# A change to a kernel

A Trainium2 kernel in raw Bass. Each change is traced through the code before it is run; then its result is given, and at the end why.

## The inputs

From the reference program:

~~~python
kernel_name = 'mk_xattn_seq_d1_seqx_r2_432b35'
~~~

The reference program's inputs, by name, type and shape:

~~~text
x: float32 [16, 256, 512]
ctx_1024: float32 [16, 256, 512]
fside_BxSx2_0: float32 [16, 256, 2]
fside_BxS2x2_0: float32 [16, 256, 2]
mask_BxS2_bf1: bool [16, 256]
L0_xattn_q_norm_g: float32 [512]
L0_xattn_q_norm_b: float32 [512]
L0_xattn_kv_norm_g: float32 [512]
L0_xattn_kv_norm_b: float32 [512]
L0_xattn_in_proj_w: float32 [1536, 512]
L0_xattn_in_proj_b: float32 [1536]
L0_xattn_out_proj_w: float32 [512, 512]
L0_xattn_out_proj_b: float32 [512]
L0_xattn_spatial_scale: float32 [16]
L0_xattn_spatial_offset: float32 [16]
L0_xattn_mlp_norm_g: float32 [512]
L0_xattn_mlp_norm_b: float32 [512]
L0_xattn_mlp_w1: float32 [2048, 512]
L0_xattn_mlp_b1: float32 [2048]
L0_xattn_mlp_w2: float32 [512, 2048]
L0_xattn_mlp_b2: float32 [512]
~~~

## The kernel

This version passes the check below. Parts that the changes do not touch are left out, as marked.

~~~python
import itertools
import math
from contextlib import ExitStack
import concourse.bass as bass
from concourse import mybir
F32 = mybir.dt.float32
F16 = mybir.dt.float16
BF16 = mybir.dt.bfloat16
U8 = mybir.dt.uint8
ALU = mybir.AluOpType
ACT = mybir.ActivationFunctionType
AX = mybir.AxisListType
P = 128
LN_EPS = 1e-05
TINY = 1e-20
HI, LO = 0, 1
# ... lines 17 to 25 left out
    def wait_ge(self, sem, value):
        if value > self.reached.get(id(sem), 0):
            self.reached[id(sem)] = value
            self.engine.wait_ge(sem, value)
def due(slot, first, every, count):
    k, rest = divmod(slot - first, every)
    return (k,) if rest == 0 and 0 <= k < count else ()
def build_block(nc, x, ctx, tok_xy, q_xy, mask, w_qkv, w_o, w_1, w_2, cols, b_o, b_2, sp_scale, sp_offset, out, w2_dram):
    B, L, D = x.shape
    T = ctx.shape[1]
    H = sp_scale.shape[1]
    HD = D // H
    FF = w_1.shape[1]
    KT = D // P
    LC, TC = L // P, T // P
    HG, HPG = H // 4, 4
    MT = FF // P
# ... lines 43 to 48 left out
    with es:
        ARENA, ARENA_END = 16512, 229344
        at, top = {}, [ARENA]
        def sb(name, shape, dt, off=None):
            size = mybir.dt.size(dt)
            for n in shape[1:]:
                size *= n
            if off is None:
                off = top[0]
                top[0] += (size + 31) // 32 * 32
                assert top[0] <= ARENA_END, (name, top[0])
            at[name] = off
            return nc.alloc_sbuf_tensor_at(name, shape, dt, offset=off)
        SOFT_RING, NAT_RING, PT_RING, STACK_RING, DIST_RING, X1_RING, U_RING, HID_RING, W2_RING = 6, 4, 9, 2, 2, 6, 2, 2, 3
# ... lines 63 to 84 left out
        w_sec = [sb(f"w_{n}", [P, 2, KT, D], F16) for n in "qkvo"]
        w_1_sb = sb("w_1", [P, 2, KT, FF], F16)
        w_2_sb = sb("w_2", [P, W2_RING, 2, D], F16)
        raw = sb("raw", [P, 4, D], F32)
        x1_n = sb("x1_n", [P, D], F32)
        x_nat = sb("x_nat", [P, 2, 2, D], F16)
        xT = sb("xT", [P, XT_RING, 2, 2 * KT, P], F16)
        w_2_last = sb("w_2_last", [P, CH, 2, D], F16, at["xT"])
        qk_parts = sb("qk_parts", [P, 3, 3, L], F16)
        stack = sb("stack", [P, STACK_RING, HPG, 2, L], F16)
        soft = sb("soft", [P, SOFT_RING, LC, T], F32)
# ... lines 96 to 101 stand in the diff
        attnT = sb("attnT", [P, 2, HG, L], F16)
        x1 = sb("x1", [P, X1_RING, D], F32)
        opening = [at["x1"] + (X1_RING - 1) * D * 4]
        def early(name, shape, dt):
            off = opening[0]
            opening[0] += (math.prod(shape[1:]) * mybir.dt.size(dt) + 31) // 32 * 32
            assert opening[0] <= at["x1"] + X1_RING * D * 4
# ... lines 109 to 150 left out
        ps_qk = bank("ps_qk")
        ps_vo = bank("ps_vo")
        ps_up = [bank("ps_up0"), bank("ps_up1")]
        ps_down = [bank("ps_down0"), bank("ps_down1")]
        def sem(name):
            return es.enter_context(nc.semaphore(name))
        def sems(name, count):
            return [sem(f"{name}{i}") for i in range(count)]
        DMA = 16
        G_Q, B_Q, G_KV, B_KV, B_IN, G_M, B_M, B_1 = 0, 4, 8, 12, 16, 28, 32, 36
        SEC_Q, SEC_K, SEC_V, SEC_O = range(4)
        ITEM, GROUP, BATCH = 1, HPG, H
# ... lines 163 to 179 left out
        LAST_CHUNK = B * N_CHUNKS - 1
        LAST_STEP = N_STEPS - CH
        HALF = D // 2
        FIRST_SLOT, LAST_SLOT = -32, DOWN + N_STEPS + 5
        s_cols, s_small, s_bo, s_b2, s_mask, s_id = [sem(n) for n in ("s_cols", "s_small", "s_bo", "s_b2", "s_mask", "s_id")]
        s_raw, s_st, s_ag, s_ve, s_rs, s_ap = sems("s_raw", 4), sem("s_st"), sem("s_ag"), sem("s_ve"), sem("s_rs"), sem("s_ap")
        s_xhi, s_xlo, s_xt = sem("s_xhi"), sem("s_xlo"), sems("s_xt", 4)
        s_qk, s_qkhi, s_qklo, s_stack = sem("s_qk"), sem("s_qkhi"), sem("s_qklo"), sems("s_stack", STACK_RING)
        s_v, s_vhi, s_vlo = sem("s_v"), sem("s_vhi"), sem("s_vlo")
# ... lines 189 to 192 left out
        s_pt, s_pv, s_ahi, s_alo = sems("s_pt", PT_RING), sem("s_pv"), sem("s_ahi"), sem("s_alo")
        s_res, s_xbo, s_o, s_x1, s_xb2 = sems("s_res", X1_RING), sem("s_xbo"), sem("s_o"), sem("s_x1"), sem("s_xb2")
        s_hst, s_hag, s_hve, s_hrs, s_hap = [sem(n) for n in ("s_hst", "s_hag", "s_hve", "s_hrs", "s_hap")]
        s_hhi, s_hlo, s_ht = sem("s_hhi"), sem("s_hlo"), sems("s_ht", 2)
        s_m1, s_u, s_gelu, s_hidhi, s_hidlo, s_m2, s_out = [
            sem(n) for n in ("s_m1", "s_u", "s_gelu", "s_hidhi", "s_hidlo", "s_m2", "s_out")]
        s_w2, s_store = sems("s_w2_", W2_RING), sems("s_store", X1_RING)
        s_w2l, s_last = sem("s_w2l"), sem("s_last")
        s_w, s_wk, s_wq, s_wc = sems("s_w", 2), sems("s_wk", KT), sems("s_wq", KT), [sems(f"s_wc{i}_", 2) for i in range(C_STAGES)]
        s_colsq, s_colsum, s_tot, s_mix, s_n2, s_pow, s_gs, s_cst = [
            sem(n) for n in ("s_colsq", "s_colsum", "s_tot", "s_mix", "s_n2", "s_pow", "s_gs", "s_cst")]
# ... lines 204 to 209 stand in the diff
        N_W, AT_W1, AT_W2 = 12, 4, 8
        BIAS_K, BIAS_Q, BIAS_V, BIAS_1 = 2, 4, 5, 6
# ... lines 212 to 223 stand in the diff
        def p_unit(run):
            return 1.0 if run < FIRST_RUNS else 1.0 / P_SCALE
        def attended(i):
            return i // HPG + 1 if i < FIRST else FIRST_HG + (i - FIRST) // RUN + 1
        def run_groups(run):
            first = 2 * run % HG
# ... lines 230 to 240 left out
        def n_qk(G, which):
            return 2 * G + which + 1
# ... lines 243 to 255 left out
        def v_ready(b, tt):
            return (s_vhi, n_half(b, tt)) if b < 2 else (s_vlo, n_half(b, tt) - FIRST_TILES)
        vo_uses = []
        for slot in range(FIRST_SLOT, LAST_SLOT):
# ... lines 260 to 262 left out
        def vo_bank(use):
            return ps_pv if use[0] == "o" and use[2] == 0 else ps_vo
        in_vo = [use for use in vo_uses if vo_bank(use) is ps_vo]
# ... lines 266 to 272 stand in the diff
            return v_ready(b, n)
        x_rows = x.rearrange("b (c p) d -> (b c) p d", p=P)
        c_rows = ctx.rearrange("b (c p) d -> (b c) p d", p=P)
        out_rows = out.rearrange("b (c p) d -> (b c) p d", p=P)
        ps_bias = {SEC_K: ps_down[0], SEC_Q: ps_down[1], SEC_V: ps_pv}
        ROWS = 32 * (KT - 1) + 1
        ps_bias_1, ps_tot = ps_up[1], ps_up[0]
        MIX = {0: 0, 1: 1, 2: 0, 4: 2, 5: 2, 6: 2, 7: 2}
# ... lines 281 to 287 stand in the diff
        mask_kept = stack[97:97 + B, 0, 0, 0, :]
        def row_of(sec):
            return row_q if sec == SEC_Q else row_kv
        def bias_rows(bank):
            return bank[0:ROWS, 0:P]
        def bias_turned(bank, c):
            return bank[:, c * P:c * P + ROWS]
        def bias_columns(bank, c):
            return bank[:, c * P:(c + 1) * P].rearrange("p (q r) -> p q r", q=KT)[:, :, 0]
        def pair(which):
            return slice(2 * which, 2 * which + 2)
        def at_tile(slot, steady, *early):
            for b, slots in enumerate(early):
                yield from ((b, n) for n in range(4) if slot == slots[n])
            for n in range(4):
                for b in due(slot, steady[n] + BATCH * len(early), BATCH, B - len(early)):
                    yield b + len(early), n
# ... lines 305 to 310 left out
        def after_first(slot, steady, second):
            if slot == second:
# ... lines 313 to 318 stand in the diff
            return 1 - G % 2
# ... lines 320 to 326 stand in the diff
        def w_src(sec):
            src = w_o if sec == SEC_O else w_qkv[:, sec * D:(sec + 1) * D]
            return src.rearrange("(k p) n -> p k n", p=P)
# ... lines 330 to 359 left out
        def sync_program(engine):
            e, gate = engine, Gate(engine)
            def load_tile(b, n):
                gate.wait_ge(s_xlo, n_tile(b - 1, n))
                e.dma_start(raw[:, n, :], (c_rows if n < 2 else x_rows)[b * 2 + n % 2]).then_inc(s_raw[n], DMA)
            def load_coordinates(b):
                gate.wait_ge(s_sq, 4 * b)
                gate.wait_ge(s_ht[0], DMA * (b - 2))
                e.dma_start(tok_rows[:], tok_xy[b:b + 1].to_broadcast([P, 2, T])).then_inc(s_xy, DMA)
            def stack_copies(G):
                b, ring = G // HG, G % STACK_RING
# ... lines 371 to 384 stand in the diff
                    gate.wait_ge(s_pv, attended(i - PT_RING))
                src = p_nat[:, i % NAT_RING, :, :, :].rearrange("p w c t -> p (w c t)")
                e.dma_start_transpose(pT[:, i % PT_RING, :, :], src).then_inc(s_pt[i % PT_RING], DMA)
            def keep_mask():
                gate.wait_ge(s_mrow, 2)
                e.dma_start(mask_kept, mask_row[:]).then_inc(s_mkept, DMA)
            def x_turn(b, n):
                gate.wait_ge(s_xlo, n_tile(b, n))
                if n < 2:
                    gate.wait_ge(s_qk, n_qk(4 * (b - 2) + 3, 1))
# ... lines 395 to 401 stand in the diff
                gate.wait_ge(s_wlo, n_piece(4, 1))
                if b == 1:
                    for ring in range(2):
                        gate.wait_ge(s_w2st[ring], n_made((MT - 1 - ring) // W2_RING * W2_RING + ring))
                e.dma_start_transpose(hT[:, b % 2, tt, :, :], h_nat[:, tt, :, :].rearrange("p w d -> p (w d)")).then_inc(s_ht[tt], DMA)
            def load_residual(t):
                ring = t % X1_RING
                if t == 0:
                    gate.wait_ge(s_wlo, n_piece(3, 1))
                if t == 2:
                    gate.wait_ge(s_wlo, n_piece(6, KT - 1))
# ... lines 413 to 420 left out
            def load_w2(s):
                ring = s % W2_RING
# ... lines 423 to 453 left out
            def load_small():
                e.dma_start(scale_neg[:], sp_scale.to_broadcast([P, H])).then_inc(s_small, DMA)
                e.dma_start(offset_sb[:], sp_offset.to_broadcast([P, H])).then_inc(s_small, DMA)
                e.dma_start(q_neg[:], q_xy).then_inc(s_small, DMA)
            def load_mask():
                e.dma_start(mask_u8[:], mask).then_inc(s_mask, DMA)
            def load_out_bias():
                e.dma_start(b_o_sb[:], b_o.to_broadcast([P, D])).then_inc(s_bo, DMA)
            def load_mlp_bias():
                e.dma_start(b_2_sb[:], b_2.to_broadcast([P, D])).then_inc(s_b2, DMA)
# ... lines 464 to 469 stand in the diff
                for sec, at_slot in ((SEC_V, -25), (SEC_O, -14)):
                    if slot == at_slot:
# ... lines 472 to 485 stand in the diff
                    p_turn(FIRST + i)
                for b, n in at_tile(slot, (-18, -17, -9, -8), (-27, -26, -20, -19), (5, 6, 8, 9), (14, 15, 23, 24)):
# ... lines 488 to 494 stand in the diff
                if slot == DOWN - 2 + LAST_STEP - MT:
                    load_w2_last()
                for b, n in at_tile(slot, (-33, -32, -21, -20), (-32, -32, -30, -30), (-2, -1, 2, 3), (6, 7, 11, 12)):
# ... lines 498 to 500 left out
                for tt in range(LC):
                    for b in due(slot, 18 + tt, BATCH, B):
                        load_residual(2 * b + tt)
                    for b in due(slot, DOWN + MT + 2 + tt, BATCH, B):
# ... lines 505 to 515 left out
        def tensor_program(engine):
            e, gate = engine, Gate(engine)
            def weight_bias(sec):
# ... lines 519 to 522 left out
                for k in range(KT):
# ... lines 524 to 527 left out
                    for q in range(KT):
                        mm = e.matmul(ps_bias[sec][32 * q:32 * q + 1, 0:P], cols_sb[:, b_ln + k:b_ln + k + 1], w_stage[sec][:, k, q * P:(q + 1) * P],
# ... lines 530 to 535 left out
            def turn_bias_1():
                gate.wait_ge(s_row, ROW_1)
                for c in range(N_CHUNKS):
                    mm = e.transpose(bias_turned(ps_bias_1, c), rows_1[0:ROWS, c * P:(c + 1) * P], ident[0:ROWS, 0:ROWS])
                mm.then_inc(s_bturn)
            def w1_bias(c, k):
                gate.wait_ge(s_wc[STAGE_OF[c]][k // 2], n_staged(c))
                for q in range(KT):
                    mm = e.matmul(ps_bias_1[32 * q:32 * q + 1, c * P:(c + 1) * P], cols_sb[:, B_M + k:B_M + k + 1], staged(c, k)[:, q * P:(q + 1) * P],
                                  start=(k == 0), stop=(k == KT - 1))
                if k == KT - 1:
                    mm.then_inc(s_brow)
            def value_bias_out():
                gate.wait_ge(s_bcol, BIAS_V)
                gate.wait_ge(s_w[1], DMA)
                for k in range(KT):
                    mm = e.matmul(ps_pv[:], bias_v[:, k, :], w_stage[SEC_O][:, k, :], start=(k == 0), stop=(k == KT - 1))
                mm.then_inc(s_brow_o)
            def column_totals():
                gate.wait_ge(s_colsum, 1)
                gate.wait_ge(s_id, ID_ONES)
                e.matmul(ps_tot[:, 0:13], one[:].to_broadcast([P, P]), sums[:, 0:13], start=True, stop=True).then_inc(s_tot)
# ... lines 558 to 565 stand in the diff
                gate.wait_ge(s_mix, 4)
                gate.wait_ge(s_id, ID_EYE)
                for n in range(3):
                    mm = e.matmul(spread_of[:, n * P:(n + 1) * P], mix[:, n:n + 1].to_broadcast([P, P]), ident[:], start=True, stop=True)
                mm.then_inc(s_spread)
            def landed(w, k):
                if w < 2:
                    gate.wait_ge((s_wk if w == AT[SEC_K] else s_wq)[k], DMA)
                elif w < AT_W1:
                    gate.wait_ge(s_w[w - 2], DMA)
# ... lines 576 to 588 stand in the diff
                    for q in range(KT):
                        block = rows[:, q * P:(q + 1) * P]
                        mm = e.matmul(gram_of(w), block, block, start=(k == 0 and q == 0), stop=(k == KT - 1 and q == KT - 1))
                mm.then_inc(s_gram)
            def qk_project():
                for G in range(N_HG):
                    b, hg = divmod(G, HG)
# ... lines 596 to 607 stand in the diff
                                yield
            def vo_project():
                for use in vo_uses:
                    kind, b, tt = use
                    if kind == "v":
                        gate.wait_ge(s_xt[tt], DMA * (b + 1))
                        gate.wait_ge(s_wlo, AT[SEC_V] + 1)
                    else:
                        gate.wait_ge(s_alo, 2 * b + 2)
                        gate.wait_ge(s_wlo, AT[SEC_O] + 1)
                    gate.wait_ge(*vo_empty(use))
                    bank = vo_bank(use)
                    for k in range(KT):
                        for xp, wp in PASSES:
                            first, last = (k, xp, wp) == (0, 0, 0), (k, xp, wp) == (KT - 1,) + PASSES[-1]
                            if kind == "v":
                                mm = e.matmul(bank[:], xT_of(b, 0)[:, tt, xp * KT + k, :],
                                              w_sec[SEC_V][:, wp, k, :], start=first, stop=last)
                            else:
                                mm = e.matmul(bank[:], attnT[:, xp, k, tt * P:(tt + 1) * P],
# ... lines 628 to 631 left out
            def scores(i):
                ring, j = (i // 4) % STACK_RING, i % 4
# ... lines 634 to 636 left out
                for lc in range(LC):
                    mm = e.matmul(ps_s[:, lc * T:(lc + 1) * T], stack[0:97, ring, j, query, lc * P:(lc + 1) * P],
# ... lines 639 to 692 left out
            def mlp_down(s):
# ... lines 694 to 699 left out
                for tt in range(LC):
                    if m == 0:
                        gate.wait_ge(s_out, 2 * (b - 1) + tt + 1)
                    for hp, wp in PASSES:
                        left, first, last = hid[:, chunk % HID_RING, i, hp, tt * P:(tt + 1) * P], (m, hp, wp) == (0,) + PASSES[0], (m, hp, wp) == (MT - 1,) + PASSES[-1]
                        if 2 * b + tt == N_TILES - 1:
                            for part in range(2):
                                mm = e.matmul(last_banks[part][:, 0:HALF], left, w_2_sb[:, s % W2_RING, wp, part * HALF:(part + 1) * HALF], start=first, stop=last)
                        else:
                            mm = e.matmul(ps_down[tt][:], left, w_2_sb[:, s % W2_RING, wp, :], start=first, stop=last)
                mm.then_inc(s_m2)
            def mlp_down_last():
                gate.wait_ge(s_w2l, CH * DMA)
                for bank, tt, at_col in ((ps_down[0][:], 0, slice(0, D)), (last_banks[0][:, 0:HALF], 1, slice(0, HALF)), (last_banks[1][:, 0:HALF], 1, slice(HALF, D))):
                    for i in range(CH):
                        gate.wait_ge(s_hidlo, LAST_CHUNK + 1 + 2 * i // CH)
                        for hp, wp in PASSES:
                            mm = e.matmul(bank, hid[:, LAST_CHUNK % HID_RING, i, hp, tt * P:(tt + 1) * P], w_2_last[:, i, wp, at_col],
# ... lines 718 to 725 left out
            def keep_busy(bank, count):
                gate.wait_ge(s_wlo, AT[SEC_K] + 1)
                for _ in range(count):
                    e.matmul(bank[:], w_sec[SEC_K][:, HI, 0, 0:P], w_sec[SEC_K][:, HI, 0, :], start=True, stop=True)
# ... lines 730 to 732 left out
            qk, vo, vo_ready, o_left = qk_project(), vo_project(), 0, 0
            for slot in range(FIRST_SLOT, LAST_SLOT + 1):
# ... lines 735 to 741 stand in the diff
                    scores(slot + 1)
                for i in due(slot, 3, ITEM, FIRST):
                    turn(i)
                for sec, at_slot in ((SEC_K, -31), (SEC_Q, -29), (SEC_V, -3)):
                    if slot == at_slot:
# ... lines 747 to 804 left out
        def scalar_program(engine):
# ... lines 806 to 842 left out
            def qk_hi(G, which):
# ... lines 844 to 848 left out
                src, hi, _ = qk_of(G, which)
                twice = src.rearrange("p (o l) -> p o l", o=1).to_broadcast([P, 2, L])
                e.activation(hi, twice, ACT.Identity, bias=qk_bias(G, which)).then_inc(s_qkhi)
            def exps(i):
                ring = i % SOFT_RING
# ... lines 854 to 867 left out
                e.activation(pT_whole[:, i % PT_RING, :, :].rearrange("p c l -> p (c l)"), ps_down[i % 2][:], ACT.Copy).then_inc(s_whole)
            def attn_hi(run):
# ... lines 870 to 875 stand in the diff
                gate.wait_ge(s_bias, H * (b - DIST_RING + 1))
                gate.wait_ge(s_d2, b)
# ... lines 878 to 886 left out
            def up_out(s):
# ... lines 888 to 893 left out
                e.activation(u[:, chunk % U_RING, i, :], ps_up[s % 2][:, 0:L], ACT.Identity, scale=up_scale[:, chunk % N_CHUNKS:chunk % N_CHUNKS + 1],
                             bias=bias_1[:, s % MT:s % MT + 1]).then_inc(s_u)
# ... lines 896 to 901 left out
                tile = u[:, LAST_CHUNK % U_RING, half_chunk(part), :]
                e.activation(tile, tile, ACT.Gelu).then_inc(s_gelu)
# ... lines 904 to 909 stand in the diff
                    for G in due(slot, QK_PROJ + 2 * which + 1, GROUP, N_HG):
# ... lines 911 to 915 left out
                for i in due(slot, 4, ITEM, FIRST):
                    whole(i)
                for i in due(slot, 0, ITEM, N_ITEMS):
# ... lines 919 to 931 left out
                for sec, at_slot in ((SEC_K, -24), (SEC_Q, -24), (SEC_V, 0)):
                    if slot == at_slot:
# ... lines 934 to 936 left out
                for sec, at_slot in ((SEC_K, -25), (SEC_Q, -20), (SEC_V, -3)):
                    if slot == at_slot:
                        weight_hi(sec, range(KT))
                for half_of in due(slot, 1, ITEM, 2):
                    weight_hi(SEC_O, range(2 * half_of, 2 * half_of + 2))
# ... lines 942 to 954 stand in the diff
                for part in due(slot, UP + CH * LAST_CHUNK + 2, CH // 2, 2):
# ... lines 956 to 958 left out
        def vector_program(engine):
# ... lines 960 to 963 left out
            def mix_columns():
                gate.wait_ge(s_tot, 1)
                for n, (g, shift) in enumerate(((2, 3), (0, 1), (7, 8))):
                    e.scalar_tensor_tensor(out=mix[:, n:n + 1], in0=ps_tot[:, shift:shift + 1], scalar=1.0 / D, in1=sums[:, g:g + 1],
                                           op0=ALU.mult, op1=ALU.add).then_inc(s_mix)
                e.tensor_scalar(bias_d[:], ps_tot[:, 4:13], 1.0 / D, None, ALU.mult).then_inc(s_mix)
            def mix_largest():
                gate.wait_ge(s_spread, 1)
                e.tensor_reduce(mix_top[:], spread_of.rearrange("p (n q) -> p n q", n=3), AX.X, ALU.max).then_inc(s_top)
            def diagonal(w):
                gate.wait_ge(s_gram, w + 1)
                gate.wait_ge(s_id, ID_EYE)
                gate.wait_ge(s_wh, w)
# ... lines 977 to 983 stand in the diff
                    gate.wait_ge(s_mix, 4)
                    e.tensor_scalar(mine, square, bias_d[:, bias:bias + 1], TINY, ALU.add, ALU.max).then_inc(s_n2)
                else:
                    e.tensor_scalar(mine, square, TINY, None, ALU.max).then_inc(s_n2)
# ... lines 988 to 1055 left out
            def bias1_columns():
                gate.wait_ge(s_bturn, ROW_1)
                turned = ps_bias_1[:].rearrange("p (m r) -> p m r", m=MT)[:, :, 0]
                e.tensor_tensor(bias_1[:], turned, cols_sb[:, B_1:B_1 + MT], ALU.add).then_inc(s_bcol)
            def weight_lo(sec, pieces):
                for k in pieces:
                    gate.wait_ge(s_whi, n_hi(AT[sec], k))
                    scale = factor[:, 2:3] if sec == SEC_O else gain[:, sec, k:k + 1]
                    sub = e.scalar_tensor_tensor(out=w_sec[sec][:, LO, k, :], in0=w_stage[sec][:, k, :], scalar=scale,
# ... lines 1065 to 1070 stand in the diff
                if k >= KT // 2:
                    gate.wait_ge(s_brow_o, 1)
                e.scalar_tensor_tensor(out=w_1_sb[:, LO, k, c * D:(c + 1) * D], in0=staged(c, k), scalar=gain_1[:, c, k:k + 1],
                                       in1=w_1_sb[:, HI, k, c * D:(c + 1) * D], op0=ALU.mult, op1=ALU.subtract).then_inc(s_wlo)
            def w2_lo(s):
                c, m = divmod(s, CH)
                gate.wait_ge(s_whi, n_hi(AT_W2, s))
                e.scalar_tensor_tensor(out=w_2_made[s % W2_RING][:, LO, :], in0=staged(N_CHUNKS + c, m), scalar=w_2_scale[:, c:c + 1],
                                       in1=w_2_made[s % W2_RING][:, HI, :], op0=ALU.mult, op1=ALU.subtract).then_inc(s_wlo)
            def masks():
                gate.wait_ge(s_mask, DMA)
                e.tensor_scalar(mask_f32[:], mask_u8[:], 0.0, -3.0e38, ALU.is_equal, ALU.mult).then_inc(s_mrow)
                gate.wait_ge(s_mrow, 1)
                e.tensor_scalar(mask_row[:], mask_f32[:], 3.0e38, None, ALU.mult).then_inc(s_mrow)
            def norm_stats(b, n):
                gate.wait_ge(s_raw[n], DMA * (b + 1))
                gate.wait_ge(s_ag, n_tile(b - 1, n))
                e.bn_stats(stats[:, n, :], raw[:, n, :]).then_inc(s_st)
# ... lines 1089 to 1092 left out
            def norm_eps(b, which):
                gate.wait_ge(s_ag, n_tile(b, 2 * which + 1))
                gate.wait_ge(s_ap, n_tile(b - 1, 2 * which + 1))
                e.tensor_scalar(shift[:, pair(which)], mean_var[:, pair(which), 0], -1.0, None, ALU.mult)
# ... lines 1097 to 1103 stand in the diff
            def v_lo(b, tt):
                hi, lo = [v_parts[:, b % 2, tt, part, :] for part in (HI, LO)]
                gate.wait_ge(s_vhi, n_half(b, tt))
                e.tensor_tensor(lo, ps_vo[:], hi, ALU.subtract).then_inc(s_vlo)
            def qk_lo(G, which):
                gate.wait_ge(s_qkhi, n_qk(G, which))
                src, hi, lo = qk_of(G, which)
                e.scalar_tensor_tensor(out=lo, in0=src, scalar=qk_bias(G, which), in1=hi[:, 0, :], op0=ALU.add, op1=ALU.subtract).then_inc(s_qklo)
            def score_max(i):
                ring = i % SOFT_RING
# ... lines 1114 to 1130 left out
            def p_lo(i):
                nat, ring = i % NAT_RING, i % SOFT_RING
# ... lines 1133 to 1182 left out
            for slot in range(FIRST_SLOT, LAST_SLOT + 1):
# ... lines 1184 to 1201 left out
                for w in range(N_W):
                    if slot == DIAGONAL[w]:
                        diagonal(w)
                    if slot == NORM[w]:
# ... lines 1206 to 1222 stand in the diff
                if slot == 5:
                    bias_out()
# ... lines 1225 to 1229 left out
                for i in due(slot, 3 + FIRST, ITEM, SPLIT):
                    p_lo(FIRST + i)
                for which in range(2):
# ... lines 1233 to 1239 stand in the diff
                        attn_lo(run)
                for chunk in steps_at(slot, UP + CH + 1, CH, LAST_CHUNK):
                    hid_lo(chunk)
                for part in due(slot, UP + CH * LAST_CHUNK + 4, CH // 2, 2):
# ... lines 1244 to 1262 stand in the diff
                        if 0 <= slot < UP:
                            qk_lo(G, which)
# ... lines 1265 to 1271 left out
        def gpsimd_program(engine):
# ... lines 1273 to 1287 left out
            def norm_apply(b, n):
                gate.wait_ge(s_rs, n_pair(b, n // 2))
                e.tensor_scalar(raw[:, n, :], raw[:, n, :], shift[:, n:n + 1], rstd[:, n:n + 1], ALU.add, ALU.mult).then_inc(s_ap)
            def h_apply(b, tt):
                t = 2 * b + tt
                gate.wait_ge(s_hrs, t + 1)
                gate.wait_ge(s_hlo, t)
                gate.wait_ge(s_d2, min(b + 3, B))
# ... lines 1296 to 1306 stand in the diff
                if tt == 1:
                    gate.wait_ge(s_bturn, ROW_Q)
                e.tensor_scalar(h_nat[:, tt, HI, :], x1_n[:], 1.0, 1.0, ALU.mult, ALU.mult).then_inc(s_hhi)
# ... lines 1310 to 1313 left out
            def p_normalise(i):
                ring = i % SOFT_RING
# ... lines 1316 to 1319 left out
            def p_hi(i):
                nat, ring = i % NAT_RING, i % SOFT_RING
# ... lines 1322 to 1363 left out
            gate.wait_ge(s_id, ID_HALF)
            e.memset(fill, 1.0).then_inc(s_id)
            gate.wait_ge(s_id, ID_FILL)
            for ring in range(STACK_RING):
                e.memset(stack[96:97, ring, :, query_side(ring), :], 1.0).then_inc(s_id)
            gate.wait_ge(s_id, ID_STACK)
            e.memset(ident[:], 1.0).then_inc(s_id)
            gate.wait_ge(s_id, ID_EYE - 1)
            e.affine_select(ident[:], ident[:], pattern=[[-1, P]], compare_op=ALU.is_equal, fill=0.0, base=0, channel_multiplier=1).then_inc(s_id)
            for slot in range(FIRST_SLOT, LAST_SLOT + 1):
# ... lines 1374 to 1380 stand in the diff
                for b, n in at_tile(slot, (-27, -24, -16, -15), (-30, -29, -28, -25), (3, 4, 5, 6), (11, 12, 16, 17)):
                    norm_apply(b, n)
                for b, n in at_tile(slot, (-20, -19, -11, -10), (-30, -29, -28, -25), (3, 4, 6, 7), (12, 13, 21, 22)):
# ... lines 1384 to 1386 left out
                for i in due(slot, -2, ITEM, N_ITEMS):
                    bias_tile(i)
                for i in due(slot, 2, ITEM, N_ITEMS):
# ... lines 1390 to 1418 left out
def kernel(**inputs):
# ... lines 1420 to 1424 left out
    B, L, D = x.shape
# ... lines 1426 to 1453 left out
~~~

## The check

Each version is built for the chip and then run in the instruction-level simulator with its race detector on. The run must end, and the outputs must be finite and agree with the reference within bounds. A version can fail by a data race, a semaphore race, a deadlock, NaN or inf, wrong values, a read of memory that it has not written, or a refusal by the build. The simulator fills memory that was never written with NaN and refuses most reads of bytes that still belong to an earlier tile.

## Change 1, to the kernel above

~~~diff
--- before.py
+++ after.py
@@ -96,6 +96,7 @@
         p_nat = sb("p_nat", [P, NAT_RING, 2, LC, T], F16)
         pT = sb("pT", [P, PT_RING, 2 * LC * TC, P], F16)
         v_parts = sb("v_parts", [P, 2, TC, 2, D], F16)
+        x_first = sb("x_first", [P, 2, 2, D], F16, at["pT"])
         pT_whole = sb("pT_whole", [P, PT_RING, TC, L], F32, at["pT"])
         v_whole = sb("v_whole", [P, 2, TC, D], F32, at["v_parts"])
         dist = sb("dist", [P, DIST_RING, LC, T], F32)
@@ -204,6 +205,7 @@
         s_whi, s_wlo, s_w2st, s_invw, s_wh = sem("s_whi"), sem("s_wlo"), sems("s_w2st", W2_RING), sem("s_invw"), sem("s_wh")
         s_mkept, s_tv, s_brow, s_bcol, s_brow_o, s_bo_all = sem("s_mkept"), sem("s_tv"), sem("s_brow"), sem("s_bcol"), sem("s_brow_o"), sem("s_bo_all")
         s_row, s_bturn = sem("s_row"), sem("s_bturn")
+        s_wpart = {1: sem("s_wpart_k"), 0: sem("s_wpart_q")}
         s_gram, s_spread, s_top = sem("s_gram"), sem("s_spread"), sem("s_top")
         ID_ONES, ID_HALF, ID_FILL, ID_STACK, ID_EYE = 1, 3, 4, 6, 8
         AT = {SEC_K: 0, SEC_Q: 1, SEC_V: 2, SEC_O: 3}
@@ -212,12 +214,12 @@
         GS = list(itertools.accumulate((2, 4, 1, 2) + (1, 1, 1, 2) + (1, 1, 1, 1)))
         GS_ALL = GS[-1] + 2
         GAINED_Q = GS[0] + 2
-        CHUNK_AT = ((-6, -4), (-2, 0), (2, 4), (6, 8), (10, 12), (14, 16), (17, 19), (20, 22))
-        GRAM = (-31, -29, -6, -2, -2) + (2, 6, 10, 14, 18, 21, 24)
-        DIAGONAL = (-29, -26, -6, -1, -1) + (3, 7, 11, 15, 19, 22, 25)
-        TOTAL = (-30, -28, -4, -1, -1) + (4, 8, 12, 16, 20, 23, 26)
-        NORM = (-28, -25, -3, 0, 0) + (5, 9, 13, 17, 21, 24, 27)
-        GAIN = (-27, -24, -3, 1, 1) + (6, 10, 14, 18, 22, 25, 28)
+        CHUNK_AT = ((-3, -2), (0, 2), (4, 6), (8, 10), (11, 13), (15, 17), (18, 20), (21, 23))
+        GRAM = (-31, -29, -6, -2, 0, 3, 7, 11, 15, 19, 22, 25)
+        DIAGONAL = (-29, -26, -5, -1, 1, 4, 8, 12, 16, 20, 23, 26)
+        TOTAL = (-30, -28, -4, -1, 1, 5, 9, 13, 17, 21, 24, 27)
+        NORM = (-28, -25, -3, -1, 2, 6, 10, 14, 18, 22, 25, 28)
+        GAIN = (-27, -23, -3, 1, 3, 7, 11, 15, 19, 23, 26, 29)
         ROW_K, ROW_Q, ROW_V, ROW_1 = 1, 2, 3, 4
         def n_piece(n, k):
             return 4 + KT * n + k + 1
@@ -266,7 +268,7 @@
         vo_before = dict(zip(in_vo[1:], in_vo))
         def vo_empty(use):
             if use not in vo_before:
-                return s_vlo, 0
+                return s_qklo, n_qk(0, 1)
             kind, b, n = vo_before[use]
             if kind == "o":
                 return s_x1, n_half(b, n)
@@ -281,7 +283,7 @@
         BIASED = (0, 1, 2, 4, 5, 6, 7)
         spread_of = ps_up[1][:, 0:3 * P]
         def gram_of(w):
-            return (ps_up[1] if w == AT[SEC_O] else ps_tot)[:, P:2 * P]
+            return ps_tot[:, P:2 * P]
         def of_tensor(w):
             return slice(13 + w, 14 + w)
         fill = attnT[:, HI, 0:2, :]
@@ -313,6 +315,8 @@
                 yield 1
             for b in due(slot, steady + BATCH, BATCH, B - 2):
                 yield b + 2
+        def x_parts(b, n):
+            return (x_first if b == 0 and n >= 2 else x_nat)[:, n % 2, :, :]
         def xT_of(b, which):
             return xT[:, (2 * b + which) % XT_RING, :, :, :]
         def query_side(G):
@@ -320,7 +324,8 @@
         def qk_of(G, which):
             place = 1 if which else 2 * (G % 2)
             his = slice(1, 3) if which else slice(0, 2)
-            return ps_qk[:, which * L:(which + 1) * L], qk_parts[:, his, place, :], qk_parts[:, 0 if which else 2, place, :]
+            bank = ps_vo[:, 0:L] if (G, which) == (0, 1) else ps_qk[:, which * L:(which + 1) * L]
+            return bank, qk_parts[:, his, place, :], qk_parts[:, 0 if which else 2, place, :]
         def qk_bias(G, which):
             sec = SEC_Q if which else SEC_K
             return bias_qkv[:, sec * KT + G % HG:sec * KT + G % HG + 1]
@@ -371,14 +376,17 @@
                 gate.wait_ge(s_qklo, n_qk(G, 1))
                 gate.wait_ge(s_score, 4 * (G - STACK_RING) + 4)
                 gate.wait_ge(s_id, ID_STACK)
-                for j in range(HPG):
+                for j in range(HPG // 2 if G == 0 else HPG):
                     src = qk_parts[32 * j:32 * j + 32, :, G % 2:G % 2 + 2, :].rearrange("p r w l -> p r (w l)")
                     dst = stack[0:96, ring, j, :, :].rearrange("p w l -> p (w l)")
                     e.dma_start(dst, src).then_inc(s_stack[ring], DMA)
-                if G % HG < STACK_RING:
-                    gate.wait_ge(s_mkept, DMA)
-                    src = mask_kept[b:b + 1, :].rearrange("p (o t) -> p o t", o=1).to_broadcast([1, HPG, T])
-                    e.dma_start(stack[96:97, ring, :, 1 - query_side(G), :], src).then_inc(s_stack[ring], DMA)
+                if b > 0 and G % HG < STACK_RING:
+                    mask_copy(G)
+            def mask_copy(G):
+                b, ring = G // HG, G % STACK_RING
+                gate.wait_ge(s_mkept, DMA)
+                src = mask_kept[b:b + 1, :].rearrange("p (o t) -> p o t", o=1).to_broadcast([1, HPG, T])
+                e.dma_start(stack[96:97, ring, :, 1 - query_side(G), :], src).then_inc(s_stack[ring], DMA)
             def p_turn(i):
                 gate.wait_ge(s_plo, n_split(i))
                 if i >= PT_RING:
@@ -395,7 +403,7 @@
                 else:
                     gate.wait_ge(s_qk, n_qk(4 * (b - 1) + 3, 0))
                     gate.wait_ge(s_v, n_half(b - 1, 1))
-                e.dma_start_transpose(xT_of(b, n // 2)[:, n % 2, :, :], x_nat[:, n % 2, :, :].rearrange("p w d -> p (w d)")).then_inc(s_xt[n], DMA)
+                e.dma_start_transpose(xT_of(b, n // 2)[:, n % 2, :, :], x_parts(b, n).rearrange("p w d -> p (w d)")).then_inc(s_xt[n], DMA)
             def h_turn(b, tt):
                 gate.wait_ge(s_hlo, n_half(b, tt))
                 gate.wait_ge(s_m1, MT * (b - 1))
@@ -464,6 +472,8 @@
             for slot in range(FIRST_SLOT, LAST_SLOT + 1):
                 if slot == -32:
                     e.dma_start(cols_sb[:], cols).then_inc(s_cols, DMA)
+                if slot == -29:
+                    load_mask()
                 for sec, at_slot in ((SEC_K, -31), (SEC_Q, -29)):
                     if slot == at_slot:
                         load_quarters(sec)
@@ -472,14 +482,16 @@
                         load_weight(sec)
                 if slot == -28:
                     load_small()
-                    load_mask()
                     load_coordinates(0)
                 if slot == 0:
                     load_out_bias()
                 if slot == 6:
                     load_mlp_bias()
-                if slot == -4:
+                if slot == -19:
                     keep_mask()
+                if slot == -13:
+                    for ring in range(STACK_RING):
+                        mask_copy(ring)
                 for G in due(slot, QK_PROJ + 4, GROUP, N_HG):
                     stack_copies(G)
                 for i in due(slot, 4 + FIRST, ITEM, SPLIT):
@@ -488,7 +500,7 @@
                     x_turn(b, n)
                 for b, tt in of_batch(slot, behind(H_APPLY, 2)):
                     h_turn(b, tt)
-                for s in due(slot, 20, ITEM, MT):
+                for s in due(slot, 21, ITEM, MT):
                     store_w2(s)
                 for s in due(slot, DOWN - 2, ITEM, LAST_STEP):
                     load_w2(s)
@@ -558,8 +570,8 @@
             def total(w):
                 gate.wait_ge(s_mix, 4)
                 gate.wait_ge(s_top, 1)
-                gate.wait_ge(s_n2, AT[SEC_O] if w == AT_W1 else w)
-                gate.wait_ge(s_wh, w + 1 if w != AT[SEC_O] else w + 2)
+                gate.wait_ge(s_n2, w)
+                gate.wait_ge(s_wh, w + 1)
                 factors = (mix_top[:, MIX[w]:MIX[w] + 1] if w in MIX else one[:]).to_broadcast([P, P])
                 e.matmul(ps_tot[:, of_tensor(w)], factors, ssq[:, w:w + 1], start=True, stop=True).then_inc(s_tot)
             def mix_spread():
@@ -576,13 +588,8 @@
                 else:
                     gate.wait_ge(s_wc[STAGE_OF[w - AT_W1]][k // 2], n_staged(w - AT_W1))
             def gram(w):
-                if w == AT[SEC_O]:
-                    gate.wait_ge(s_top, 1)
-                elif w == AT_W1:
-                    gate.wait_ge(s_n2, w - 1)
-                else:
-                    gate.wait_ge(s_n2, w)
-                    gate.wait_ge(s_wh, w)
+                gate.wait_ge(s_n2, w)
+                gate.wait_ge(s_wh, w)
                 for k in range(KT):
                     landed(w, k)
                     rows = upper_halves(w, k)
@@ -596,12 +603,18 @@
                     for which, sec in ((0, SEC_K), (1, SEC_Q)):
                         for tt in range(LC):
                             gate.wait_ge(s_xt[2 * which + tt], DMA * (b + 1))
-                        gate.wait_ge(s_qklo, n_qk(G, which) - 1)
-                        gate.wait_ge(s_wlo, AT[sec] + 1)
+                        if (G, which) != (0, 1):
+                            gate.wait_ge(s_qklo, n_qk(G, which) - 1)
+                        if G > 0:
+                            gate.wait_ge(s_wlo, AT[sec] + 1)
                         for k in range(KT):
+                            if G == 0 and k < KT - 1:
+                                gate.wait_ge(s_wpart[sec], k + 1)
+                            elif G == 0:
+                                gate.wait_ge(s_wlo, AT[sec] + 1)
                             for wp, xp in PASSES:
                                 last = (k, wp, xp) == (KT - 1,) + PASSES[-1]
-                                mm = e.matmul(ps_qk[:, which * L:(which + 1) * L], w_sec[sec][:, wp, k, hg * P:(hg + 1) * P],
+                                mm = e.matmul(qk_of(G, which)[0], w_sec[sec][:, wp, k, hg * P:(hg + 1) * P],
                                               xT_of(b, which)[:, :, xp * KT + k, :], start=(k, wp, xp) == (0, 0, 0), stop=last)
                                 if last:
                                     mm.then_inc(s_qk)
@@ -735,7 +748,7 @@
                 if slot == -32:
                     warm(10, ps_down[0], ps_down[1])
                     column_totals()
-                for at_slot, count in ((-30, 1), (-28, 1), (-8, 8), (-6, 6)):
+                for at_slot, count in ((-30, 1), (-28, 1), (-8, 8), (-6, 2)):
                     if slot == at_slot:
                         warm(count, ps_pv)
                 if -1 <= slot < UP:
@@ -870,6 +883,12 @@
                 gate.wait_ge(s_pv, attended(RUN * run + RUN - 1))
                 gate.wait_ge(s_o, n_half(2 * run // HG - 1, 1))
                 e.activation(attnT[:, HI, run_groups(run), :], run_bank(), ACT.Copy, scale=p_unit(run)).then_inc(s_ahi)
+            def stack_rest():
+                gate.wait_ge(s_qklo, n_qk(0, 1))
+                gate.wait_ge(s_id, ID_STACK)
+                for j in range(HPG // 2, HPG):
+                    src = qk_parts[32 * j:32 * j + 32, :, 0:2, :].rearrange("p r w l -> p r (w l)")
+                    e.dma_start(stack[0:96, 0, j, :, :].rearrange("p w l -> p (w l)"), src).then_inc(s_stack[0], DMA)
             def dist_square(b, c):
                 gate.wait_ge(s_xy, DMA * (b + 1))
                 gate.wait_ge(s_cst, 1)
@@ -904,6 +923,8 @@
             for slot in range(FIRST_SLOT, LAST_SLOT + 1):
                 if slot == -32:
                     columns_square()
+                if slot == -3:
+                    stack_rest()
                 for k in due(slot, 2 + FIRST, 2, SPLIT // 2):
                     scaled_sums(FIRST // 2 + k)
                 for which in range(2):
@@ -942,13 +963,13 @@
                 if slot == -6:
                     dist_sqrt(0)
                 for c in range(2):
-                    if slot == -22:
+                    if slot == (-22, -19)[c]:
                         dist_square(0, c)
                     for b in after_first(slot, -1 + c, 7 + c):
                         dist_square(b, c)
-                for step in due(slot, 2, ITEM, MT):
+                for step in due(slot, 3, ITEM, MT):
                     w1_hi(*divmod(step, KT))
-                for s in due(slot, 18, ITEM, MT):
+                for s in due(slot, 19, ITEM, MT):
                     w2_hi(s)
                 for chunk in steps_at(slot, UP + CH - 1, CH, LAST_CHUNK):
                     mlp_gelu(chunk)
@@ -977,7 +998,7 @@
                 e.scalar_tensor_tensor(out=diag_out[:], in0=gram_of(w), scalar=1.0, in1=ident[:], op0=ALU.mult, op1=ALU.mult,
                                        accum_out=ssq[:, w:w + 1]).then_inc(s_wh)
             def square_norm(w):
-                gate.wait_ge(s_tot, w + 3 if w == AT[SEC_O] else w + 2)
+                gate.wait_ge(s_tot, w + 2)
                 mine, square = norm2[:, w:w + 1], ps_tot[:, of_tensor(w)]
                 if w in BIASED:
                     bias = {AT[s]: s for s in (SEC_K, SEC_Q, SEC_V)}.get(w, 5 + w - AT_W1)
@@ -1065,6 +1086,8 @@
                                                  in1=w_sec[sec][:, HI, k, :], op0=ALU.mult, op1=ALU.subtract)
                     if k == KT - 1:
                         sub.then_inc(s_wlo)
+                    elif sec in s_wpart:
+                        sub.then_inc(s_wpart[sec])
             def w1_lo(c, k):
                 gate.wait_ge(s_whi, n_hi(AT_W1 + c, k))
                 gate.wait_ge(s_brow, 3)
@@ -1097,7 +1120,7 @@
                 e.tensor_scalar(var_eps[:, pair(which)], mean_var[:, pair(which), 1], LN_EPS, None, ALU.add).then_inc(s_ve)
             def x_lo(b, n):
                 gate.wait_ge(s_xhi, n_tile(b, n))
-                e.tensor_tensor(x_nat[:, n % 2, LO, :], raw[:, n, :], x_nat[:, n % 2, HI, :], ALU.subtract).then_inc(s_xlo)
+                e.tensor_tensor(x_parts(b, n)[:, LO, :], raw[:, n, :], x_parts(b, n)[:, HI, :], ALU.subtract).then_inc(s_xlo)
             def h_lo(b, tt):
                 gate.wait_ge(s_hhi, n_half(b, tt))
                 e.tensor_tensor(h_nat[:, tt, LO, :], x1_n[:], h_nat[:, tt, HI, :], ALU.subtract).then_inc(s_hlo)
@@ -1206,17 +1229,18 @@
                         square_norm(w)
                     if slot == GAIN[w]:
                         gains(w)
-                if slot == 29:
+                if slot == 30:
                     hidden_norm()
-                if slot == 31:
+                if slot == 32:
                     hidden_scales()
-                if slot == -26:
+                if slot == -27:
                     small_negate()
+                if slot == -25:
+                    masks()
                 if slot == -21:
                     bias_column(SEC_K)
                 if slot == -5:
                     bias_column(SEC_Q)
-                    masks()
                     score_factors()
                 if slot == 3:
                     bias_v_spread()
@@ -1233,7 +1257,7 @@
                     for G in due(slot, QK_PROJ + 2 * which + 1, GROUP, N_HG):
                         if not 0 <= slot < UP:
                             qk_lo(G, which)
-                if slot == -4:
+                if slot == -5:
                     small_scale()
                 for run in due(slot, ATTEND + 1, RUN, N_RUNS):
                     if slot >= UP:
@@ -1244,19 +1268,19 @@
                     hid_lo_last(part)
                 if slot == DOWN + N_STEPS + 1:
                     mlp_out_last()
-                for sec, pieces, at_slot in ((SEC_K, range(1), -26), (SEC_K, range(1, KT), -25), (SEC_Q, range(KT), -20),
+                for sec, pieces, at_slot in ((SEC_K, range(1), -26), (SEC_K, range(1, 2), -24), (SEC_K, range(2, 3), -23), (SEC_K, range(3, KT), -22), (SEC_Q, range(KT), -20),
                                             (SEC_V, range(KT), -3)):
                     if slot == at_slot:
                         weight_lo(sec, pieces)
                 for half_of in due(slot, 1, ITEM, 2):
                     weight_lo(SEC_O, range(2 * half_of, 2 * half_of + 2))
-                for b, n in at_tile(slot, (-19, -18, -10, -9), (-30, -28, -25, -24), (4, 5, 7, 8), (13, 14, 22, 23)):
+                for b, n in at_tile(slot, (-19, -18, -10, -9), (-30, -28, -25, -23), (4, 5, 7, 8), (13, 14, 22, 23)):
                     x_lo(b, n)
                 for b, tt in of_batch(slot, behind(H_APPLY, 1)):
                     h_lo(b, tt)
-                for step in due(slot, 3, ITEM, MT):
+                for step in due(slot, 4, ITEM, MT):
                     w1_lo(*divmod(step, KT))
-                for s in due(slot, 19, ITEM, MT):
+                for s in due(slot, 20, ITEM, MT):
                     w2_lo(s)
                 for which in range(2):
                     for G in due(slot, QK_PROJ + 2 * which + 1, GROUP, N_HG):
@@ -1296,11 +1320,13 @@
                 e.tensor_scalar(x1_n[:], x1[:, t % X1_RING, :], shift[:, 4 + tt:5 + tt], rstd[:, 4 + tt:5 + tt], ALU.add, ALU.mult).then_inc(s_hap)
             def x_hi(b, n):
                 gate.wait_ge(s_ap, n_tile(b, n))
-                if n < 2:
+                if b == 1 and n < 2:
+                    gate.wait_ge(s_xt[n], DMA)
+                elif n < 2:
                     gate.wait_ge(s_xt[n + 2], DMA * b)
-                else:
+                elif b > 0:
                     gate.wait_ge(s_xt[n - 2], DMA * (b + 1))
-                e.tensor_scalar(x_nat[:, n % 2, HI, :], raw[:, n, :], 1.0, 1.0, ALU.mult, ALU.mult).then_inc(s_xhi)
+                e.tensor_scalar(x_parts(b, n)[:, HI, :], raw[:, n, :], 1.0, 1.0, ALU.mult, ALU.mult).then_inc(s_xhi)
             def h_hi(b, tt):
                 gate.wait_ge(s_hap, n_half(b, tt))
                 gate.wait_ge(s_ht[tt], DMA * b)
@@ -1374,7 +1400,7 @@
                 for w in range(AT_W1):
                     if slot == NORM[w]:
                         norm_root(w)
-                if slot == 30:
+                if slot == 31:
                     norm_root(N_W)
                 for b, which in at_pair(slot, (-28, -16), (-30, -28), (3, 5), (11, 16)):
                     norm_rstd(b, which)
~~~

### Trace

1. Hunks in order.
- `x_first`: 2·2·D·2 bytes per partition, laid over `pT`.
- Two semaphores, `s_wpart[1]` (K) and `s_wpart[0]` (Q).
- Retimed CHUNK_AT, GRAM, DIAGONAL, TOTAL, NORM, GAIN.
- `vo_empty`: the first ps_vo user waits for `s_qklo` 2.
- `gram_of`: always ps_tot[:, P:2P].
- `x_parts` chooses `x_first` for b=0, n>=2.
- `qk_of(0,1)` moves to ps_vo[:, 0:L].
- Sync: G=0 copies j=0,1 only. Mask copies for rings 0 and 1 move to slot -13, `load_mask` to -29, `keep_mask` to -19, `store_w2` to 21+s.
- Tensor: `total` and `gram` waits unified, K/Q projection gated per piece for G=0, fewer warm matmuls.
- Scalar: `stack_rest` issues j=2,3 at slot -3; `dist_square(0,1)` at -19; `w1_hi` and `w2_hi` one slot later.
- Vector: retimed masks, small ops, K lo pieces, `x_lo`, `w1_lo`, `w2_lo`; `s_wpart` increments.
- GpSimd: new `x_hi` waits, `norm_root(N_W)` at 31.

2. `x_first`. From `w_2_sb[..., wp, :]` against a [P,D] PSUM bank and HALF, D fits one bank, so D<=512 and `x_first` is at most 4096 bytes. It covers the first ring entries of pT. Writers are `x_hi` and `x_lo` through `x_parts(b, n)`; the last reader is `x_turn`, also through `x_parts`. All three were changed, and n=2,3 map to index 0,1. Can `whole(0)` (slot 4) or a later `p_turn` overwrite it before the transposes have read it? The Q projection for G=0 waits `gate.wait_ge(s_xt[2 * which + tt], DMA * (b + 1))`, thus s_xt[2] and s_xt[3] >= 16. The full count means the DMA has landed, and the stack, scores, exps and `whole` all follow from that product. Ordered. Whether another early tile lies over pT is in left-out lines.

3. `x_hi` waits. b=0: n<2 waits for 0, n>=2 waits for nothing, and both have fresh memory. b=1, n=0: the last reader of x_nat[0] is x_turn(0,0), closed by `gate.wait_ge(s_xt[n], DMA)`. b=1, n=2 waits s_xt[0] >= 32, which is x_turn(1,0). b=2, n=0 waits s_xt[2] >= 32, which is x_turn(1,2). `x_lo` waits `s_xhi` for its own tile, and its order -30,-28,-25,-23 keeps the counter rising 1,2,3,4. Nothing is unguarded.

4. Q product in ps_vo. The dropped wait kept TensorE out of the ps_qk bank while K was evacuated. Is it still needed? (0,1) now writes another bank. (1,0) writes ps_qk and waits s_qklo >= n_qk(1,0)-1 = 2, so both reads of K are over. The first V product into ps_vo waits s_qklo >= 2; `qk_lo(0,1)` itself waited for `qk_hi`, so both readers are done. The prep banks printed are ps_down, ps_pv and ps_up, none of them ps_vo. [P,L] fp32 fits the bank, since ps_qk held two such halves.

5. Could the new V wait deadlock? V needs `s_wlo` 3, from vector slot -3. `qk_lo(0,1)` depends only on K/Q work issued ahead of it. With qk_lo at QK_PROJ+3 ahead of `weight_lo` in the slot loop, V already followed it if QK_PROJ <= -6. QK_PROJ is not printed, but scores(0) is issued from slot -1 and stack copies at QK_PROJ+4, which makes that range likely.

6. Per-piece weights. K lo pieces are range(1), (1,2), (2,3), (3,KT). With KT=4, `s_wpart` gets 1,2,3 and `s_wlo` gets the last piece. Tensor at k=0,1,2 waits 1,2,3, and at k=3 waits s_wlo 1 (K) or 2 (Q). Keys 1 and 0 equal SEC_K and SEC_Q. Hi pieces precede lo through `s_whi`. V does not enter `s_wpart`. Counts agree.

7. Stack counts. Ring 0 before: 4 copies plus mask = 80. Now mask 16, sync 32, scalar 32 = 80. Ring 1: mask 16 early, four copies 64 = 80. Could a reader wait for only the copies, 64? The Trainium skill's DMA page says completion is not FIFO on an issuing engine, so such a wait would have been unsound already; the actual wait line is left out. Later batches still issue the mask inside `stack_copies`.

8. `stack_rest`: source partitions 64..127 in halves j=2,3 and columns 0:2, the same as G%2=0. It waits s_qklo 2, so all parts are written; scalar `qk_hi(0,1)` is at QK_PROJ+3. If QK_PROJ were -6, `qk_hi(0,1)` would come after `stack_rest` in slot -3 and hang. QK_PROJ of -7 or -8 is clear. The value is not printed, so the question stays open, though `bias_column(SEC_Q)` at -5 and the stack copies' old neighbour `keep_mask` at -4 fit -8. Plain DMA from ACT is legal. A later overwrite of place 1 depends on the s_stack[0] wait in left-out lines of `qk_hi`; the total is unchanged.

9. Masks. Load -29, `masks` -25 (waits s_mask), keep -19 (waits s_mrow 2), copies -13 (wait s_mkept 16). mask_kept occupies partitions 97 and up; mask copies write partition 96 on side `1 - query_side`, and the memsets write 96 on the other side. No overlap, and no cycle: vector -25 needs only the load.

10. ps_tot chain. From w=1 on, gram(w) waits s_n2>=w and s_wh>=w, so every earlier vector read of the bank is finished. diagonal(w) waits s_gram w+1; total(w) waits s_wh w+1; square_norm(w) waits s_tot w+2, being column_totals plus totals 0..w. Each of these waits holds one engine until the other's step before it is done, so there is no collision, and column 13+w is apart from P:2P. O formerly used ps_up[1] with its own counts (w+2, w+3); those exceptions are all removed together.

11. Slots. Each tuple has 12 entries. w=3: gram -2, diagonal, total and norm at -1; vector loops diagonal before norm, and tensor's total waits only for the diagonal. w=4: gram 0 needs norm(3) at -1. w=10: gram 22 needs norm(9) at vector 22, which needs total(9) at 21. w=11: gram 25, norm(10) 25, total(10) 24. Acyclic. Chunk loads precede grams: chunk 0 at -3,-2 before 0; chunk 7 at 21,23 before 25.

12. Weight pieces. w1_hi(c) starts at 3+4c, gains at 3,7,11,15; w2 starts at 19,23,27,31, gains at 19,23,26,29. load_residual(0) at slot 18 needs piece (3,1), lo slot 17; t=2 at slot 34 needs piece (6,3), lo slot 31. h_turn(1) waits for store 15, issued on the same sync queue now at slot 36. The batch-1 residual loads only at 34 and 35 and the output projection and norm follow, so its h_turn should come later than 36, though H_APPLY is not printed.

13. Weighing. No printed line gives a fault. The riskiest new access is the Q product in ps_vo, closed by `return s_qklo, n_qk(0, 1)`, followed by `x_first` over pT, closed by the s_xt waits. Remaining doubt lies in unseen aliases, QK_PROJ and the s_stack waits. The forecast is a pass.

Verdict before the run: it passes the check (chance of passing: 77 in 100).

### Result

The version passed the check. It also gave the right result on a Trainium2 chip.

## Why change 1 passed

A near version deadlocked:

~~~text
DeadlockException: Deadlock detected!
simulate(): machine quiescent with 63 timeline(s) still parked — deadlock:
  core 0 I-11800: parked on SemWait { wait: SyncWait { sync_type: semaphore, id: 228, ant_name: Some("s_wh"), wait_mode: sem_ge_imm, wait_value: Some(5), wait_reg: None }, receive_overhead_ns: 29 }
  core 0 I-11819: p
~~~

From that version to this one:

~~~diff
--- before.py
+++ after.py
@@ -219,5 +219,5 @@
         DIAGONAL = (-29, -26, -5, -1, 1, 4, 8, 12, 16, 20, 23, 26)
         TOTAL = (-30, -28, -4, -1, 1, 5, 9, 13, 17, 21, 24, 27)
-        NORM = (-28, -25, -3, 0, 2, 6, 10, 14, 18, 22, 25, 28)
+        NORM = (-28, -25, -3, -1, 2, 6, 10, 14, 18, 22, 25, 28)
         GAIN = (-27, -23, -3, 1, 3, 7, 11, 15, 19, 23, 26, 29)
         ROW_K, ROW_Q, ROW_V, ROW_1 = 1, 2, 3, 4
@@ -284,5 +284,5 @@
         spread_of = ps_up[1][:, 0:3 * P]
         def gram_of(w):
-            return (ps_up[1] if w == AT[SEC_O] else ps_tot)[:, P:2 * P]
+            return ps_tot[:, P:2 * P]
         def of_tensor(w):
             return slice(13 + w, 14 + w)
@@ -571,6 +571,6 @@
                 gate.wait_ge(s_mix, 4)
                 gate.wait_ge(s_top, 1)
-                gate.wait_ge(s_n2, AT[SEC_O] if w == AT_W1 else w)
-                gate.wait_ge(s_wh, w + 1 if w != AT[SEC_O] else w + 2)
+                gate.wait_ge(s_n2, w)
+                gate.wait_ge(s_wh, w + 1)
                 factors = (mix_top[:, MIX[w]:MIX[w] + 1] if w in MIX else one[:]).to_broadcast([P, P])
                 e.matmul(ps_tot[:, of_tensor(w)], factors, ssq[:, w:w + 1], start=True, stop=True).then_inc(s_tot)
@@ -589,11 +589,6 @@
                     gate.wait_ge(s_wc[STAGE_OF[w - AT_W1]][k // 2], n_staged(w - AT_W1))
             def gram(w):
-                if w == AT[SEC_O]:
-                    gate.wait_ge(s_top, 1)
-                elif w == AT_W1:
-                    gate.wait_ge(s_n2, w - 1)
-                else:
-                    gate.wait_ge(s_n2, w)
-                    gate.wait_ge(s_wh, w)
+                gate.wait_ge(s_n2, w)
+                gate.wait_ge(s_wh, w)
                 for k in range(KT):
                     landed(w, k)
@@ -1004,5 +999,5 @@
                                        accum_out=ssq[:, w:w + 1]).then_inc(s_wh)
             def square_norm(w):
-                gate.wait_ge(s_tot, w + 3 if w == AT[SEC_O] else w + 2)
+                gate.wait_ge(s_tot, w + 2)
                 mine, square = norm2[:, w:w + 1], ps_tot[:, of_tensor(w)]
                 if w in BIASED:
~~~

The easiest place to break was the norm chain of the output weight, w=3, because the change moves w=4 from beside it to later slots. In the earlier kernel both grams stood at slot -2, both diagonals and totals at -1 and both norms at 0, so the paired counts could be met.

The near version kept those counts but had `gram(4)` at slot 0. `total(3)` at slot -1 waited for `s_wh` to reach w + 2 = 5, which needs `diagonal(4)`. That needs `gram(4)`, which TensorE issues only after `total(3)`. The message's parked wait, `s_wh` at 5, fits this; that I-11800 is `total(3)` is likely. On VectorE, `square_norm(3)` at slot 0 likewise waited for `s_tot` 6, ahead of `diagonal(4)` at slot 1.

In this version `gate.wait_ge(s_wh, w + 1)` asks for 4, met by `diagonal(3)`, and `gate.wait_ge(s_tot, w + 2)` asks for 5, met by `column_totals` and totals 0 to 3. `gram(4)` then waits for `s_n2` 4, which `square_norm(3)` now gives at slot -1. That same wait makes it safe to put every gram in `ps_tot`. The deciding rule comes from the code: a wait must not need an increment that stands behind it on its own queue.

The trace in hindsight. The forecast was right. Steps 10 and 11 decided it: the counts w + 1 and w + 2 need nothing later than tensor w, and slots -2, -1, -1, -1 for w=3 come before `gram(4)` at 0. Step 10 saw that the exceptions w+2 and w+3 go together but did not say that keeping them would hang. Step 13 ranked `ps_vo` and `x_first` as riskier, while the near run shows the norm chain was the fragile place. Steps 5 and 8 guessed at the unprinted QK_PROJ; step 7 rested on an unseen `s_stack` wait, step 12 on the unprinted H_APPLY, and step 2 left other tiles over `pT` open. The pass settles those doubts for the simulator, and the chip gave the right result.

To carry over. When two chains that shared slots are pulled apart, recount every wait that had covered both, and check that no wait needs an increment whose producer is issued later on the waiting queue.
